# A change to a kernel

A Trainium2 kernel in Tile. Each change is traced through the code before it is run; then its result is given, and at the end why.

## The reference

~~~python
import numpy as np
import jax
import jax.numpy as jnp
def _softmax(x, axis=-1):
    return jax.nn.softmax(x, axis=axis)
def _gelu(x):
    return jax.nn.gelu(x, approximate=True)
def _silu(x):
    return jax.nn.silu(x)
def _sigmoid(x):
    return jax.nn.sigmoid(x)
def _layernorm(x, axis=-1, eps=1e-05):
    m = jnp.mean(x, axis=axis, keepdims=True)
    v = jnp.var(x, axis=axis, keepdims=True)
    return (x - m) / jnp.sqrt(v + eps)
def _scatter_add(tgt, idx, src, axis=0):
    return tgt.at[idx].add(src)
def _segment_sum(src, seg, n):
    return jax.ops.segment_sum(src, seg, n)
kernel_name = 'mk_xattn_seq_d1_seqx_r4_95ed9b'
def setup_inputs(seed: int=0):
    np.random.seed(seed)
    _w = jnp.asarray
    def _rec_inputs():
        import jax
        import jax.numpy as jnp
        _rk = jax.random.key(seed)
        x = 7.22e-05 + 1 * jax.random.normal(jax.random.fold_in(_rk, 1), (4, 512, 512), jnp.float32)
        _lenS = 512 - jax.random.randint(jax.random.fold_in(_rk, 7), (4,), 0, max(1, 512 // 4) + 1, jnp.int32)
        _lenS2 = 512 - jax.random.randint(jax.random.fold_in(_rk, 8), (4,), 0, max(1, 512 // 4) + 1, jnp.int32)
        _ctx_2048P = jax.random.normal(jax.random.fold_in(_rk, 11), (4, 16, 512), jnp.float32)
        _ctx_2048c = jax.random.dirichlet(jax.random.fold_in(_rk, 511), 0.3 * jnp.ones((16,), jnp.float32), (4, 512))
        _ctx_2048t = jnp.einsum('bsk,bkd->bsd', _ctx_2048c, _ctx_2048P)
        _ctx_2048t = _ctx_2048t * jax.lax.rsqrt(jnp.mean(jnp.square(_ctx_2048t)) + 1e-12) * 0.953939
        ctx_2048 = 2.81802e-05 + 1.00001 * (_ctx_2048t + 0.3 * jax.random.normal(jax.random.fold_in(_rk, 611), (4, 512, 512), jnp.float32))
        _validS = jnp.arange(512)[None, :] < _lenS[:, None]
        _validS2 = jnp.arange(512)[None, :] < _lenS2[:, None]
        _causal = jnp.tril(jnp.ones((512, 512), dtype=bool))
        mask_BxS2_bf1 = jnp.ones((4, 512), dtype=bool)
        return (x, ctx_2048, mask_BxS2_bf1)
    x, ctx_2048, mask_BxS2_bf1 = _rec_inputs()
    def _L0_xattn_setup():
        import jax, jax.numpy as jnp
        import numpy as np
        D = 512
        H = 16
        HD = D // H
        INNER = 4 * D
        EPS = 1e-05
        def layer_norm(x, w, b):
            mu = jnp.mean(x, axis=-1, keepdims=True)
            var = jnp.mean(jnp.square(x - mu), axis=-1, keepdims=True)
            return (x - mu) * jax.lax.rsqrt(var + EPS) * w + b
        key = jax.random.key(seed)
        ks = jax.random.split(key, 12)
        B, LQ, LK = (4, 256, 512)
        std = 0.02
        inp = {'hidden_states': jax.random.normal(ks[0], (B, LQ, D), jnp.float32), 'encoder_hidden_states': jax.random.normal(ks[1], (B, LK, D), jnp.float32), 'encoder_attention_mask': jnp.ones((B, LK), dtype=bool), 'ln1_w': jnp.ones((D,), jnp.float32), 'ln1_b': jnp.zeros((D,), jnp.float32), 'q_w': jax.random.normal(ks[2], (D, D), jnp.float32) * std, 'q_b': jnp.zeros((D,), jnp.float32), 'k_w': jax.random.normal(ks[3], (D, D), jnp.float32) * std, 'k_b': jnp.zeros((D,), jnp.float32), 'v_w': jax.random.normal(ks[4], (D, D), jnp.float32) * std, 'v_b': jnp.zeros((D,), jnp.float32), 'cproj_w': jax.random.normal(ks[5], (D, D), jnp.float32) * std, 'cproj_b': jnp.zeros((D,), jnp.float32), 'ln2_w': jnp.ones((D,), jnp.float32), 'ln2_b': jnp.zeros((D,), jnp.float32), 'fc_w': jax.random.normal(ks[6], (D, INNER), jnp.float32) * std, 'fc_b': jnp.zeros((INNER,), jnp.float32), 'proj_w': jax.random.normal(ks[7], (INNER, D), jnp.float32) * std, 'proj_b': jnp.zeros((D,), jnp.float32)}
        return inp
    _L0_xattn_all = _L0_xattn_setup()
    _L0_xattn_in = {k: v for k, v in _L0_xattn_all.items() if k in ('ln1_w', 'ln1_b', 'q_w', 'q_b', 'k_w', 'k_b', 'v_w', 'v_b', 'cproj_w', 'cproj_b', 'ln2_w', 'ln2_b', 'fc_w', 'fc_b', 'proj_w', 'proj_b')}
    del _L0_xattn_all
    return {'x': x, 'ctx_2048': ctx_2048, 'mask_BxS2_bf1': mask_BxS2_bf1, 'L0_xattn_ln1_w': _L0_xattn_in['ln1_w'], 'L0_xattn_ln1_b': _L0_xattn_in['ln1_b'], 'L0_xattn_q_w': _L0_xattn_in['q_w'], 'L0_xattn_q_b': _L0_xattn_in['q_b'], 'L0_xattn_k_w': _L0_xattn_in['k_w'], 'L0_xattn_k_b': _L0_xattn_in['k_b'], 'L0_xattn_v_w': _L0_xattn_in['v_w'], 'L0_xattn_v_b': _L0_xattn_in['v_b'], 'L0_xattn_cproj_w': _L0_xattn_in['cproj_w'], 'L0_xattn_cproj_b': _L0_xattn_in['cproj_b'], 'L0_xattn_ln2_w': _L0_xattn_in['ln2_w'], 'L0_xattn_ln2_b': _L0_xattn_in['ln2_b'], 'L0_xattn_fc_w': _L0_xattn_in['fc_w'], 'L0_xattn_fc_b': _L0_xattn_in['fc_b'], 'L0_xattn_proj_w': _L0_xattn_in['proj_w'], 'L0_xattn_proj_b': _L0_xattn_in['proj_b']}
def reference(x, ctx_2048, mask_BxS2_bf1, L0_xattn_ln1_w, L0_xattn_ln1_b, L0_xattn_q_w, L0_xattn_q_b, L0_xattn_k_w, L0_xattn_k_b, L0_xattn_v_w, L0_xattn_v_b, L0_xattn_cproj_w, L0_xattn_cproj_b, L0_xattn_ln2_w, L0_xattn_ln2_b, L0_xattn_fc_w, L0_xattn_fc_b, L0_xattn_proj_w, L0_xattn_proj_b):
    import jax
    import jax.numpy as jnp
    def _L0_xattn_ref(hidden_states, encoder_hidden_states, encoder_attention_mask, ln1_w, ln1_b, q_w, q_b, k_w, k_b, v_w, v_b, cproj_w, cproj_b, ln2_w, ln2_b, fc_w, fc_b, proj_w, proj_b):
        import jax, jax.numpy as jnp
        import numpy as np
        D = 512
        H = 16
        HD = D // H
        INNER = 4 * D
        EPS = 1e-05
        def layer_norm(x, w, b):
            mu = jnp.mean(x, axis=-1, keepdims=True)
            var = jnp.mean(jnp.square(x - mu), axis=-1, keepdims=True)
            return (x - mu) * jax.lax.rsqrt(var + EPS) * w + b
        B, LQ, _ = hidden_states.shape
        LK = encoder_hidden_states.shape[1]
        residual = hidden_states
        x = layer_norm(hidden_states, ln1_w, ln1_b)
        q = (x @ q_w + q_b).reshape(B, LQ, H, HD).transpose(0, 2, 1, 3)
        k = (encoder_hidden_states @ k_w + k_b).reshape(B, LK, H, HD).transpose(0, 2, 1, 3)
        v = (encoder_hidden_states @ v_w + v_b).reshape(B, LK, H, HD).transpose(0, 2, 1, 3)
        scale = 1.0 / np.sqrt(HD).astype(np.float32)
        scores = jnp.einsum('bhqd,bhkd->bhqk', q, k) * scale
        mask = encoder_attention_mask[:, None, None, :]
        mask_value = jnp.finfo(scores.dtype).min
        scores = jnp.where(mask, scores, mask_value)
        attn = jax.nn.softmax(scores, axis=-1)
        out = jnp.einsum('bhqk,bhkd->bhqd', attn, v)
        out = out.transpose(0, 2, 1, 3).reshape(B, LQ, D)
        out = out @ cproj_w + cproj_b
        hidden = out + residual
        residual = hidden
        y = layer_norm(hidden, ln2_w, ln2_b)
        y = jax.nn.gelu(y @ fc_w + fc_b, approximate=True)
        y = y @ proj_w + proj_b
        return residual + y
    x = _L0_xattn_ref(x, ctx_2048, mask_BxS2_bf1, L0_xattn_ln1_w, L0_xattn_ln1_b, L0_xattn_q_w, L0_xattn_q_b, L0_xattn_k_w, L0_xattn_k_b, L0_xattn_v_w, L0_xattn_v_b, L0_xattn_cproj_w, L0_xattn_cproj_b, L0_xattn_ln2_w, L0_xattn_ln2_b, L0_xattn_fc_w, L0_xattn_fc_b, L0_xattn_proj_w, L0_xattn_proj_b)
    return x
_drawn_inputs = setup_inputs
def setup_inputs(seed=0):
    import zlib
    import numpy as np
    out = dict(_drawn_inputs(seed))
    spreads = {'L0_xattn_ln1_w': (1.0, 0.6),
     'L0_xattn_ln1_b': (0.0, 0.8),
     'L0_xattn_q_b': (0.0, 0.8),
     'L0_xattn_k_b': (0.0, 0.8),
     'L0_xattn_v_b': (0.0, 0.1),
     'L0_xattn_cproj_b': (0.0, 0.1),
     'L0_xattn_ln2_w': (1.0, 0.2),
     'L0_xattn_ln2_b': (0.0, 0.342),
     'L0_xattn_fc_b': (0.0, 0.1),
     'L0_xattn_proj_b': (0.0, 0.1)}
    factors = {'L0_xattn_q_w': 7.391, 'L0_xattn_k_w': 7.323}
    for name, (base, spread) in spreads.items():
        noise = np.random.default_rng([zlib.crc32(name.encode()), seed]).standard_normal(out[name].shape)
        drawn = base * np.exp(spread * noise) if base else spread * noise
        out[name] = jnp.asarray(drawn.astype(out[name].dtype))
    for name, factor in factors.items():
        out[name] = (out[name] * factor).astype(out[name].dtype)
    return out
~~~

## The kernel

This version passes the check below. Parts that the changes do not touch are left out, as marked.

~~~python
from contextlib import ExitStack
import numpy as np
import concourse.bass as bass
import concourse.tile as tile
from concourse import mybir
from concourse.bass import ts
from concourse.masks import make_identity
from concourse._compat import with_exitstack
F32 = mybir.dt.float32
U8 = mybir.dt.uint8
AF = mybir.ActivationFunctionType
ALU = mybir.AluOpType
PSUM = bass.MemoryType.PSUM
FMAX = float(np.finfo(np.float32).max)
EPS = 1e-5
P = 128
B, L, D, H = 4, 512, 512, 16
HD = D // H
INNER = 4 * D
NT = L // P
ND = D // P
NG = ND
HG = H // NG
NF = INNER // P
NQ = 4
FQ = NF // NQ
NI = P // HD
NW = B * NG
AHEAD = 3
SPLIT = 1
FIRST = 2
LAG = 4
IN_G = (1, 3, 5, 7)
IN_XE = (25, 27, 29, 31)
AT = {u: (u - 5) // 2 for u in (5, 7, 9, 11, 13, 15, 17, 19, 53, 55, 57, 59, 61, 63)}
BY_ACT = ((1, 1), (1, 2))
NORM_ACT = BY_ACT + ((2, 0),)
MW = 8
WARM = 9
PW = 2 * NT * HG * HD
LN1W, LN1B, QB, KB, LN2W, LN2B, FCB = 0, 4, 8, 12, 16, 20, 24
NVEC = 24 + NF
@with_exitstack
def xattn_block(ctx: ExitStack, tc: tile.TileContext, x, encT, mask, q_w, k_w, v_w, c_w, fc_w, p_w, vecs, rows, out):
    nc = tc.nc
    scale = float(np.float32(1.0) / np.sqrt(HD).astype(np.float32))
    def pools(stack, **bufs):
        return [stack.enter_context(tc.tile_pool(name=n, bufs=k)) for n, k in bufs.items()]
    const, keep, hids, tiles, small = pools(ctx, const=1, keep=1, hids=6, tiles=4, small=4)
    dram = ctx.enter_context(tc.tile_pool(name="dram", bufs=1, space=bass.MemoryType.DRAM))
    ps_acc = ctx.enter_context(tc.tile_pool(name="ps_acc", bufs=4, space=PSUM))
    att = ctx.enter_context(ExitStack())
    one, two, five = pools(att, one=1, two=2, five=5)
    ps_sc = att.enter_context(tc.tile_pool(name="ps_sc", bufs=1, space=PSUM))
    ctx.enter_context(tc.manual_schedule())
    ident = const.tile([P, P], F32, tag="ident", name="ident")
    vec = const.tile([P, NVEC], F32, tag="vec", name="vec")
    row = const.tile([P, 3, D], F32, tag="row", name="row")
    m8 = one.tile([P, L], U8, tag="m8", name="m8")
    nhalf = const.tile([P, NT], F32, tag="nhalf", name="nhalf")
    qb = const.tile([P, NG], F32, tag="qb", name="qb")
    wc = one.tile([P, ND, D], F32, tag="wc", name="wc")
    xe = one.tile([P, NI * (PW + 2 * HD)], F32, tag="xe", name="xe")
    gt = const.tile([P, NI * (PW + 2 * HD)], F32, tag="gt", name="gt")
    eT, xT = (xe[:, i * ND * L : (i + 1) * ND * L].rearrange("p (d l) -> p d l", d=ND) for i in range(2))
    gT = [gt[:, i * FQ * L : (i + 1) * FQ * L].rearrange("p (k l) -> p k l", k=FQ) for i in range(2)]
    pbt = const.tile([P, NF * D], F32, tag="pbt", name="pbt")
    ptt = const.tile([P, 3 * (NF // 2) * (D // 2)], F32, tag="ptt", name="ptt")
    pb = pbt.rearrange("p (c i n) -> p c i n", c=NF // 2, i=2)
    pt = ptt.rearrange("p (s c n) -> p s c n", s=3, c=NF // 2)
    ys = const.tile([P, 3, 2, L // 2], F32, tag="ys", name="ys")
    wsum = const.tile([P, 2, 3, 2, P], F32, tag="wsum", name="wsum")
    def k_q(w, i):
        n = w % 4 * 2 + i
        return pbt[:, n * D : (n + 1) * D]
    def mlp_w(n):
        n = n % MW + MW
        return pbt[:, n * D : (n + 1) * D]
    def score_tile():
        n = count[2] % 6
        count[2] += 1
        n = n // 2 * 4 + n % 2
        return ptt[:, n * D : (n + 1) * D]
    def score_pair():
        n = (count[2] - 1) % 6 // 2 * 4
        return ptt[:, n * D : (n + 2) * D]
    def kqv_w(w, i):
        n = 4 * i + 2 + w % 2
        return ptt[:, n * D : (n + 1) * D].rearrange("p (d f) -> p d f", d=ND)
    S = {}
    count = [0, 0, 0, 0, 0]
    Q = [nc.sync]
    def acc_tile(name):
        return ps_acc.tile([P, D], F32, tag="acc", name=name)
    def ln_stat(key, t, src):
        if t == 0:
            S["mv", key] = small.tile([P, NT, 2], F32, tag="mv", name=f"mv{key[0]}_{key[1]}")
        st = small.tile([P, 6], F32, tag="st", name=f"st{key[0]}_{key[1]}_{t}")
        nc.vector.bn_stats(st, src)
        nc.vector.bn_aggr(S["mv", key][:, t, :], st)
    def ln_rs(key):
        ve = small.tile([P, NT], F32, tag="ve", name=f"ve{key[0]}_{key[1]}")
        nc.gpsimd.tensor_scalar(ve, S["mv", key][:, :, 1], EPS, 1.0, ALU.add, ALU.mult)
        rs = small.tile([P, NT], F32, tag="rs", name=f"rs{key[0]}_{key[1]}")
        nc.gpsimd.tensor_tensor(rs, ve, nhalf, ALU.pow)
        S["rs", key] = rs
        if key in NORM_ACT:
            nm = small.tile([P, NT], F32, tag="nm", name=f"nm{key[0]}_{key[1]}")
            nc.gpsimd.tensor_tensor(nm, S["mv", key][:, :, 0], rs, ALU.mult)
            nc.gpsimd.tensor_scalar(nm, nm, -1.0, 0.0, ALU.mult, ALU.add)
            S["nm", key] = nm
    def ln_norm(key, t, dst, src):
        if key in NORM_ACT:
            nc.scalar.activation(
                dst, src, AF.Identity, bias=S["nm", key][:, t : t + 1], scale=S["rs", key][:, t : t + 1]
            )
            return
        nc.vector.tensor_scalar(
            dst, src, S["mv", key][:, t, 0:1], S["rs", key][:, t : t + 1], ALU.subtract, ALU.mult
        )
    def ln_turn(key, d, xn, dst):
        w, bi = (LN1W, LN1B) if key[0] == 1 else (LN2W, LN2B)
        tp = acc_tile(f"tp{key[0]}_{key[1]}_{d}")
        for t in range(NT):
            nc.tensor.transpose(tp[:, ts(t, P)], xn[t][:, ts(d, P)], ident)
        wd, bd = vec[:, w + d : w + d + 1], vec[:, bi + d : bi + d + 1]
        if d in (1, 2) and key not in BY_ACT:
            nc.vector.tensor_scalar(dst[:, d, :], tp, wd, bd, ALU.mult, ALU.add)
        else:
            nc.scalar.activation(dst[:, d, :], tp, AF.Identity, bias=bd, scale=wd)
    def queue(b):
        return Q[0] if b else nc.sync
    def load_enc(b):
        for d in range(ND):
            queue(b).dma_start(out=eT[:, d, :], in_=encT[b, ts(d, P), :])
    def load_x(b):
        S["xn", b] = [tiles.tile([P, D], F32, tag="xn", name=f"xn1_{b}_{t}") for t in range(NT)]
        for t in range(NT):
            queue(b).dma_start(out=S["xn", b][t], in_=x[b, ts(t, P), :])
    def ln1(b, part):
        xn = S["xn", b]
        for t in range(NT):
            if part == 2:
                ln_norm((1, b), t, xn[t], xn[t])
            elif t // 2 == part:
                ln_stat((1, b), t, xn[t])
        if part == 1:
            ln_rs((1, b))
    def ln1_turn(b, d):
        ln_turn((1, b), d, S["xn", b], xT)
    def load_mask(b, queue):
        queue.dma_start(out=m8, in_=mask[b : b + 1, :].broadcast_to([P, L]))
    def make_mb(b):
        mb = one.tile([P, L], F32, tag="mb", name=f"mb_{b}")
        nc.vector.tensor_scalar(mb, m8, 0.0, FMAX, ALU.is_equal, ALU.mult)
        if b + 1 < B:
            load_mask(b + 1, nc.gpsimd)
        S["mb", b] = mb
    def load_w(w, queue=None, names=("wk", "wq", "wv")):
        if w >= NW:
            return
        g = w % NG
        for i, (n, src) in enumerate((("wk", k_w), ("wq", q_w), ("wv", v_w))):
            if n in names:
                S[n, w] = kqv_w(w, i)
                (queue or Q[0]).dma_start(out=S[n, w], in_=src[:, g, :, :])
    def prep_k(w):
        b, g = divmod(w, NG)
        kT = k_q(w, 0)
        acc = acc_tile(f"acck_{w}")
        for d in range(ND):
            nc.tensor.matmul(acc, S["wk", w][:, d, :], eT[:, d, :], start=(d == 0), stop=(d == ND - 1))
        load_w(w + 2, names=("wk",))
        nc.scalar.activation(kT, acc, AF.Identity, bias=vec[:, KB + g : KB + g + 1], scale=1.0)
        S["kT", w] = kT
    def prep_q(w):
        b, g = divmod(w, NG)
        qT = k_q(w, 1)
        acc = acc_tile(f"accq_{w}")
        for d in range(ND):
            nc.tensor.matmul(acc, S["wq", w][:, d, :], xT[:, d, :], start=(d == 0), stop=(d == ND - 1))
        load_w(w + 2, names=("wq",))
        nc.scalar.activation(qT, acc, AF.Identity, bias=qb[:, g : g + 1], scale=-scale)
        S["qT", w] = qT
    def prep_v(w):
        b = w // NG
        v = five.tile([P, NT, P], F32, tag="v", name=f"v_{w}")
        acc = acc_tile(f"accv_{w}")
        for t in range(NT):
            for d in range(ND):
                nc.tensor.matmul(
                    acc[:, ts(t, P)], eT[:, d, ts(t, P)], S["wv", w][:, d, :],
                    start=(d == 0), stop=(d == ND - 1),
                )
        load_w(w + 2, names=("wv",))
        nc.scalar.copy(v, acc.rearrange("p (t f) -> p t f", t=NT))
        S["v", w] = v
        if w:
            v_bias(w)
    def v_bias(w):
        v, bias = S["v", w], row[:, 2, ts(w % NG, P)]
        nc.gpsimd.tensor_tensor(v, v, bias[:, None, :].broadcast_to([P, NT, P]), ALU.add)
    def scores(w, qt):
        if qt == 0:
            S["sums", w] = small.tile([P, NT, HG], F32, tag="sums", name=f"sums_{w}")
        qT, kT, sums = S["qT", w], S["kT", w], S["sums", w]
        sc = ps_sc.tile([P, HG, L], F32, tag="sc", name=f"sc_{w}_{qt}")
        for h in range(HG):
            r = slice(h * HD, (h + 1) * HD)
            nc.tensor.matmul(sc[:, h, :], qT[r, ts(qt, P)], kT[r, :], start=True, stop=True)
        for h in range(HG):
            s = score_tile()
            mn = small.tile([P, 1], F32, tag="mn", name=f"mn_{w}_{qt}_{h}")
            nc.vector.tensor_tensor_reduce(
                out=s, in0=sc[:, h, :], in1=S["mb", w // NG], scale=1.0, scalar=FMAX,
                op0=ALU.add, op1=ALU.min, accum_out=mn,
            )
            nc.scalar.activation(s, s, AF.Exp, bias=mn, scale=-1.0, accum_out=sums[:, qt, h : h + 1])
            if h % 2:
                S["ps", w, qt, h // 2] = score_pair()
    def turn(w, qt):
        half, q = divmod(qt, 2)
        if q == 0:
            S["tb", w, half] = two.tile([P, NI, PW + 2 * HD], F32, tag="tb", name=f"tb_{w}_{half}")
        tb = S["tb", w, half]
        tv = tb[:, :, :PW].rearrange("p j (a t h q) -> p a h t j q", a=2, t=NT, h=HG)
        two_heads = [(tv[:, q, 2 * k : 2 * k + 2], S["ps", w, qt, k]) for k in range(HG // 2)]
        for k in range(HG // 2 - q):
            nc.vector.transpose(*two_heads[k])
        if q == 0:
            return
        rs = small.tile([P, 2, HG], F32, tag="rsum", name=f"rsum_{w}_{half}")
        nc.vector.reciprocal(rs, S["sums", w][:, 2 * half : 2 * half + 2, :])
        rr = one.tile([P, 2, HG, HD], F32, tag="rr", name=f"rr_{w}_{half}")
        nc.scalar.copy(rr, rs[:, :, :, None].broadcast_to([P, 2, HG, HD]))
        nc.vector.transpose(*two_heads[-1])
        nc.vector.transpose(
            tb[:, :, PW:].rearrange("p j (a q) -> p a j q", a=2), rr.rearrange("p a h d -> p (a h d)")
        )
        waiting.append((w, half))
        if w < NW - 1 or half == 0:
            exchange()
    waiting, held = [], []
    def exchange():
        while waiting:
            w, half = waiting[0]
            if 2 * w + half not in IN_G + IN_XE:
                if held:
                    return
                held.append((w, half))
            waiting.pop(0)
            copies(w, half)
    def copies(w, half):
        tb = S["tb", w, half]
        pair = 2 * w + half
        if pair in IN_G or pair in IN_XE:
            pT = (gt if pair in IN_G else xe).rearrange("p (i n) -> p i n", i=NI)
        else:
            pT = one.tile([P, NI, PW + 2 * HD], F32, tag="pT", name=f"pT_{w}_{half}")
        for d in range(NI):
            for i in (0, 2, 1, 3):
                j = (i + d) % NI
                q = nc.scalar if w == NW - 1 and half and i % 2 else nc.sync
                q.dma_start(out=pT[ts(j, HD), i], in_=tb[ts(i, HD), j])
        S["pT", w, half] = pT
    def attend(w, half):
        b, g = divmod(w, NG)
        if g == 0 and half == 0:
            S["oT", b] = one.tile([P, NG, L], F32, tag="oT", name=f"oT_{b}")
        v, pT = S["v", w], S["pT", w, half]
        av = acc_tile(f"av_{w}_{half}")
        o = S["oT", b][:, g, ts(half, 2 * P)]
        shape, kw = "p (a i q) -> p a i q", dict(a=2, i=NI)
        pv = pT[:, :, :PW].rearrange("p i (a t h q) -> p t h a i q", a=2, t=NT, h=HG)
        p = [[pv[:, t, h] for h in range(HG)] for t in range(NT)]
        r = pT[:, :, PW:].rearrange("p i (a q) -> p a i q", a=2)
        for t in range(NT):
            for h in range(HG):
                nc.tensor.matmul(
                    av[ts(h, HD), : 2 * P].rearrange(shape, **kw), v[:, t, ts(h, HD)], p[t][h],
                    start=(t == 0), stop=(t == NT - 1),
                )
        o, a = o.rearrange(shape, **kw), av[:, : 2 * P].rearrange(shape, **kw)
        nc.vector.tensor_tensor(o, a, r, ALU.mult)
        if (w, half) in held:
            held.remove((w, half))
        exchange()
    def add_row(h, i):
        nc.gpsimd.tensor_tensor(h, h, row[:, i, :], ALU.add)
    def stays(b, t):
        return b == 0 or b == SPLIT and t < 2
    def load_h(b, *ts_):
        if ("xa", b) not in S:
            S["xa", b] = dram.tile([L, D], F32, tag=f"xa{b}", name=f"xa{b}")
        for t in ts_:
            if b == B - 1:
                S["h", b, t] = k_q(t // 2, t % 2)
            else:
                pool, tag = (hids, "hid") if stays(b, t) else (tiles, "xn")
                S["h", b, t] = pool.tile([P, D], F32, tag=tag, name=f"h_{b}_{t}")
            Q[0].dma_start(out=S["h", b, t], in_=x[b, ts(t, P), :])
            if stays(b, t):
                S["hid", b, t] = S["h", b, t]
    def c_bias(b):
        for t in range(NT):
            add_row(S["h", b, t], 0)
    def cproj(b, t):
        h = S["h", b, t]
        acc = acc_tile(f"accc_{b}_{t}")
        for g in range(NG):
            nc.tensor.matmul(acc, S["oT", b][:, g, ts(t, P)], wc[:, g, :], start=(g == 0), stop=(g == NG - 1))
        nc.vector.tensor_tensor(h, acc, h, ALU.add)
        if not stays(b, t):
            (nc.sync if b == B - 1 else nc.gpsimd).dma_start(out=S["xa", b][ts(t, P), :], in_=h)
    def load_xn(b):
        for t in range(NT):
            S["h", b, t] = tiles.tile([P, D], F32, tag="xn", name=f"hn_{b}_{t}")
            Q[0].dma_start(out=S["h", b, t], in_=S["xa", b][ts(t, P), :])
    def load_hid(b, ts_):
        for t in ts_:
            if ("hid", b, t) not in S:
                S["hid", b, t] = hids.tile([P, D], F32, tag="hid", name=f"hid_{b}_{t}")
            Q[0].dma_start(out=S["hid", b, t], in_=S["xa", b][ts(t, P), :])
        for t in ts_:
            add_row(S["hid", b, t], 1)
    def stat2(b, t):
        ln_stat((2, b), t, S["h", b, t])
    def norm2(b, t):
        h = S["h", b, t]
        y = tiles.tile([P, D], F32, tag="xn", name=f"xn2_{b}_{t}") if stays(b, t) else h
        S.setdefault(("yn", b), {})[t] = y
        ln_norm((2, b), t, y, h)
    def proj_bias(b):
        for t in range(NT):
            if stays(b, t):
                add_row(S["hid", b, t], 1)
    def ln2_turn(b, d):
        if d == 0:
            S["yT", b] = keep.tile([P, ND, L], F32, tag="yT", name=f"yT_{b}")
        ln_turn((2, b), d, S["yn", b], S["yT", b])
# ... lines 341 to 349 left out
    def load_mlp():
        while count[0] < len(weights) and (count[0] < MW or weights[count[0] - MW][3] < count[1]):
            name, b, f, _ = weights[count[0]]
            w = mlp_w(count[0])
            if name == "fc":
                w = w.rearrange("p (d f) -> p d f", d=ND)
            Q[0].dma_start(out=w, in_=fc_w[:, f, :, :] if name == "fc" else p_w[ts(f, P), :])
            S[name + "w", b, f] = w
            count[0] += 1
    NP = NF // 2
    HL = L // 2
    def sub(o, x0, x1, engine=None):
        (engine or nc.vector).tensor_tensor(o, x0, x1, ALU.subtract)
    def add(engine, o, x0, x1):
        engine.tensor_tensor(o, x0, x1, ALU.add)
    def a_sums(a11, a12, a21, a22, s1, s2, s3, s4, engine=None):
        add(engine or nc.vector, s1, a21, a22)
        sub(s3, a11, a21, engine)
        sub(s2, s1, a11, engine)
        sub(s4, a12, s2, engine)
    def b_sums(b11, b12, b21, b22, t1, t2, t3, t4):
        sub(t1, b12, b11)
        sub(t2, b22, t1)
        sub(t3, b22, b12)
        sub(t4, b21, t2)
    def y_blocks(b):
        return [S["yT", b][:, 2 * k : 2 * k + 2, j * HL : (j + 1) * HL] for k in range(2) for j in range(2)]
    def y_sums(b):
        y11, y12, y21, y22 = y_blocks(b)
        e = nc.vector if b else nc.gpsimd
        sub(ys[:, 0], y12, y11)
        sub(ys[:, 1], y22, ys[:, 0])
        sub(y12, y22, y12, e)
        sub(ys[:, 2], y21, ys[:, 1], e)
    def acc_half(name):
        return acc_tile(name).rearrange("p (i l) -> p i l", i=2)
    def fc_seven(b, c, g, a, s, half):
        y11, t3, y21, y22 = y_blocks(b)
        t1, t2, t4 = (ys[:, i] for i in range(3))
        s1, s2, s3, s4 = s
        q1, q26 = (acc_half(f"{n}_{b}_{c}") for n in ("q1", "q26"))
        q57, q34 = (half(f"{n}_{b}_{c}") for n in ("q57", "q34"))
        p1 = small.tile([P, HL], F32, tag="p1", bufs=1, name=f"p1_{b}_{c}")
        g = g.rearrange("p i (j l) -> p (i j) l", j=2)
        def product(o, x, y):
            for k in range(2):
                nc.tensor.matmul(o, x[:, k], y[:, k], start=(k == 0), stop=(k == 1))
# ... lines 397 to 414 left out
    def raw_pair(b, c):
        return [S["fcw", b, 2 * c + i] for i in range(2)]
    def fc_sums():
        while count[3] < len(fc_pairs) and count[3] < count[4] + 2:
            b, c = fc_pairs[count[3]]
            if ("fcw", b, 2 * c + 1) not in S:
                return
            x, y = raw_pair(b, c)
            s = wsum[:, count[3] % 2]
            a_sums(x[:, :2], x[:, 2:], y[:, :2], y[:, 2:], s[:, 0], s[:, 1], y[:, :2], s[:, 2], nc.gpsimd)
            S["ws", b, c] = s[:, 0], s[:, 1], y[:, :2], s[:, 2]
            count[3] += 1
    def fc(b, f):
        q, k = divmod(f, FQ)
        acc = acc_tile(f"accf_{b}_{f}")
        for d in range(ND):
            nc.tensor.matmul(acc, S["fcw", b, f][:, d, :], S["yT", b][:, d, :], start=(d == 0), stop=(d == ND - 1))
        nc.scalar.activation(
            gT[q % 2][:, k, :], acc, AF.Gelu_apprx_tanh, bias=vec[:, FCB + f : FCB + f + 1], scale=1.0
        )
        count[1] += 1
        load_mlp()
    def fc_by_pair(b, c):
        q, k = divmod(2 * c, FQ)
        fc_seven(b, c, gT[q % 2][:, k : k + 2, :], raw_pair(b, c), S["ws", b, c], acc_half)
        count[1] += 2
        count[4] += 1
        load_mlp()
        fc_sums()
    def proj(b, q, t):
        acc = acc_tile(f"accp_{b}_{q}_{t}")
        for k in range(FQ):
            nc.tensor.matmul(
                acc, gT[q % 2][:, k, ts(t, P)], S["pw", b, q * FQ + k], start=(k == 0), stop=(k == FQ - 1)
            )
        h = S["hid", b, t]
        nc.vector.tensor_tensor(h, acc, h, ALU.add)
        if q == NQ - 1:
            (nc.gpsimd if b == 0 else nc.sync).dma_start(out=out[b, ts(t, P), :], in_=h)
        count[1] += 1
        load_mlp()
        fc_sums()
    wa = [gt[:, i * 2048 : i * 2048 + 1024].rearrange("p (i d f) -> p i d f", i=2, d=ND) for i in range(2)]
    ws = [gt[:, i * 2048 + 1024 : i * 2048 + 2048].rearrange("p (i k f) -> p i k f", i=4, k=2) for i in range(2)]
    def load_wa(c):
        for i in range(2):
            nc.sync.dma_start(out=wa[c % 2][:, i], in_=fc_w[:, 2 * c + i, :, :])
    def sum_wa(c):
        a = wa[c % 2]
        a_sums(a[:, 0, :2], a[:, 0, 2:], a[:, 1, :2], a[:, 1, 2:], *(ws[c % 2][:, i] for i in range(4)))
    def p_sums(c):
        c = slice(c, c + 2)
        b11, b12, b21, b22 = (pb[:, c, k, j * HL : (j + 1) * HL] for k in range(2) for j in range(2))
        b_sums(b11, b12, b21, b22, pt[:, 0, c], pt[:, 1, c], b12, pt[:, 2, c])
    def last_mlps():
        last, = pools(ctx, last=1)
        ps_last = ctx.enter_context(tc.tile_pool(name="ps_last", bufs=4, space=PSUM))
        ga = last.tile([P, NP, 2, L], F32, tag="ga", name="ga")
        gs = last.tile([P, 3, NP, HL], F32, tag="gs", name="gs")
        hl = last.tile([P, NT, D], F32, tag="hl", name="hl")
        for t in range(NT):
            S["hid", SPLIT + 1, t] = hl[:, t]
        p1p, u2p, u3p = (last.tile([P, 2, HL], F32, tag=n, name=n) for n in ("p1p", "u2p", "u3p"))
        p1s = last.tile([P, 2, P], F32, tag="p1s", name="p1s")
        tt = last.tile([P, 4, 3, NP // 2, P], F32, tag="tt", name="tt")
        w_more = wsum.rearrange("p a s k f -> p (a s k) f")
        x_more = [
            gt[:, n : n + NP // 2 * P].rearrange("p (c n) -> p c n", c=NP // 2) for n in (1024, 1536, 3072)
        ]
        def more(i):
            return [w_more[:, 4 * n : 4 * n + 4] if i == 4 else tt[:, i, n] for n in range(3)]
        def quarters(m):
            return [m[:, i * NP // 2 : (i + 1) * NP // 2, ts(j, P)] for i in range(2) for j in range(2)]
        def w_sums(i, w):
            w11, w12, w21, w22 = quarters(w)
            t1, t2, t4 = more(i)
            return [lambda o=o, x=x, y=y: sub(o, x, y) for o, x, y in (
                (t1, w12, w11), (t2, w22, t1), (w12, w22, w12), (t4, w21, t2)
            )]
        def x_sums(x, free):
            x11, x21, x12, x22 = quarters(x)
            s1, s2, s4 = free if isinstance(free, list) else quarters(free)[:3]
            add(nc.vector, s1, x21, x22)
            sub(s2, s1, x11)
            sub(x21, x11, x21)
            sub(s4, x12, s2, nc.gpsimd)
        def forty_nine(b, name, o, x, w, free, i):
# ... lines 502 to 506 left out
            r57, r34 = (
                ps_last.tile([P, 4, P], F32, tag="half", name=f"{n}{name}_{b}") for n in ("r57", "r34")
# ... lines 509 to 511 left out
            def product(r, x, w):
                for c in range(NP // 2):
                    nc.tensor.matmul(r, x[:, c], w[:, c], start=(c == 0), stop=(c == NP // 2 - 1))
# ... lines 515 to 526 left out
        def half_tile(name):
            return ps_last.tile([P, 2, HL], F32, tag="half", name=name)
        def g_sums(c):
            c = slice(c, c + 2)
            a11, a12, a21, a22 = (ga[:, c, k, j * HL : (j + 1) * HL] for j in range(2) for k in range(2))
            a_sums(a11, a12, a21, a22, gs[:, 0, c], gs[:, 1, c], a21, gs[:, 2, c])
        def fc_pair(b, c, sums):
            sums()
            fc_seven(b, c, ga[:, c], [wa[c % 2][:, i] for i in range(2)],
                     [ws[c % 2][:, i] for i in range(4)], half_tile)
        def project(b, pairs, sums, turns, middle):
            g11, g12, g21, g22 = (ga[:, :, k, j * HL : (j + 1) * HL] for j in range(2) for k in range(2))
            b11, b12, b21, b22 = (pb[:, :, k, j * HL : (j + 1) * HL] for k in range(2) for j in range(2))
            t1, t2, t3, t4 = pt[:, 0], pt[:, 1], b12, pt[:, 2]
            s1, s2, s3, s4 = gs[:, 0], gs[:, 1], g21, gs[:, 2]
            def product(o, a, w, ts_=range(2)):
                for t in ts_:
                    for c in pairs:
                        nc.tensor.matmul(
                            o[:, t], a[:, c, ts(t, P)], w[:, c], start=(c == pairs[0]), stop=(c == pairs[-1])
                        )
            def hid(i, j, t):
                return S["hid", b, 2 * i + t][:, j * HL : (j + 1) * HL]
            def join(engine, i, j, src):
                for t in range(2):
                    add(engine, hid(i, j, t), src[:, t], hid(i, j, t))
            def store(i, j):
                for t in range(2):
                    nc.sync.dma_start(out=out[b, ts(2 * i + t, P), j * HL : (j + 1) * HL], in_=hid(i, j, t))
# ... lines 556 to 627 left out
        half = FIRST * FQ // 2
# ... lines 629 to 633 left out
        def split(n):
            for _ in range(n):
                to_split.pop(0)()
        for b, pairs, new in (
            (SPLIT, range(half, NP), range(half)), (SPLIT + 1, range(NP), ()), (SPLIT + 2, range(NP), ())
        ):
            for c in pairs:
                def sums(b=b, c=c):
                    if c + 1 < NP:
                        sum_wa(c + 1)
                    split(splits.get((b, c), 0))
# ... lines 645 to 663 left out
            g_sums(NP - 2)
            def sums(b=b, new=new):
                for c in new[::2]:
                    p_sums(c)
                if b + 1 < B:
                    load_hid(b + 1, range(NT))
            def turns(b=b):
                if b + 1 < B:
                    run(turns2(b + 1))
                if b == SPLIT:
                    load_xn(B - 1)
            def middle(b=b):
                if b + 1 < B:
                    y_sums(b + 1)
                    sum_wa(0)
            project(b, pairs, sums, turns, middle)
    CHAIN, TURN = 3.4, 0.5
    def do(fn):
        return [(0.0, fn)]
    def A(w):
        if w >= NW:
            return []
        return [
            (CHAIN, lambda: prep_k(w)),
            (CHAIN, lambda: prep_q(w)),
            (CHAIN, lambda: prep_v(w)),
        ]
    def C(b):
        return [(CHAIN, lambda t=t: cproj(b, t)) for t in range(NT)]
    def turns1(b):
        return [(TURN, lambda d=d: ln1_turn(b, d)) for d in range(ND)]
    def turns2(b):
        return [(TURN, lambda d=d: ln2_turn(b, d)) for d in range(ND)]
    def FC(b, q):
        if b < SPLIT:
            return [(2 * CHAIN * 7 / 8, lambda c=c: fc_by_pair(b, c)) for c in range(q * FQ // 2, (q + 1) * FQ // 2)]
        return [(CHAIN, lambda f=f: fc(b, f)) for f in range(q * FQ, (q + 1) * FQ)]
    def PJ(b, q):
        return [(CHAIN, lambda t=t: proj(b, q, t)) for t in range(NT)]
    def inputs(b):
        ln = [(0.0, lambda part=part: ln1(b, part)) for part in range(3)]
        return do(lambda: load_x(b)), ln, turns1(b), do(lambda: load_enc(b))
    def run(work, budget=None):
        spent = 0.0
        while work and (budget is None or spent + work[0][0] / 2 <= budget):
            cost, fn = work.pop(0)
            fn()
            spent += cost
        return spent
# ... lines 713 to 715 left out
    nc.gpsimd.memset(nhalf, -0.5)
    load_enc(0)
    load_w(0, nc.sync, ("wv",))
    load_x(0)
    load_w(1, nc.sync, ("wk",))
    load_w(0, nc.sync, ("wq",))
    warm = acc_tile("warm")
    for _ in range(WARM):
        nc.tensor.matmul(warm[:, :P], ident, ident, start=True, stop=True)
    nc.sync.dma_start(out=row, in_=rows[None, :, :].broadcast_to([P, 3, D]))
    load_mask(0, nc.sync)
    load_w(1, nc.sync, ("wv", "wq"))
    load_mlp()
    for part in range(3):
        ln1(0, part)
    prep_k(0)
    prep_v(0)
    prep_k(1)
    run(turns1(0))
    x1, x2, x3, x4 = inputs(1)
    run(x1)
    load_h(0, *range(NT))
    nc.sync.dma_start(out=wc, in_=c_w)
    make_mb(0)
    nc.vector.tensor_scalar(qb, vec[:, QB : QB + NG], 0.0, -scale, ALU.add, ALU.mult)
    prep_q(0)
    v_bias(0)
    first = [[] for _ in range(NW)]
    later = [[] for _ in range(NW)]
    k2, q2, v2 = A(2)
    k3, q3, v3 = A(3)
    k4, q4, v4 = A(4)
    k5, q5, v5 = A(5)
    k6, q6, v6 = A(6)
    first[0] = (
        [(CHAIN, lambda: prep_v(1))], [v2, k2] + x2[:1], [k3, (CHAIN, lambda: (prep_v(3), load_enc(1)))] + x2[1:2],
        [(CHAIN, lambda: prep_q(1))]
    )
    first[1] = [q2] + x2[2:], [k4], [v4], [q3]
    first[2] = x3[:2] + [k5], x3[2:], [v5], [q4]
    first[3] = [q5], [k6], [v6], [q6] + do(lambda: c_bias(0))
    mlp = []
    for p in range(SPLIT):
        mlp += FC(p, 0) + FC(p, 1) + PJ(p, 0) + FC(p, 2) + PJ(p, 1) + FC(p, 3) + PJ(p, 2) + PJ(p, 3)
    mlp += FC(SPLIT, 0) + FC(SPLIT, 1) + PJ(SPLIT, 0) + PJ(SPLIT, 1)
    def some(n):
        taken = []
        while n > 0:
            n -= 1 if mlp[0][0] == CHAIN else 2
            taken.append(mlp.pop(0))
        assert n == 0
        return taken
    def hid_(b, *ts_):
        return do(lambda: load_hid(b, ts_))
    def h_(b, *ts_):
        return do(lambda: load_h(b, *ts_))
    def cb(b):
        return do(lambda: c_bias(b))
    def pb_(b):
        return do(lambda: proj_bias(b))
    def rs(b):
        return do(lambda: ln_rs((2, b)))
    def stat(b, *ts_):
        return do(lambda: [stat2(b, t) for t in ts_])
    def norm(b, *ts_):
        return do(lambda: [norm2(b, t) for t in ts_])
    x1, x2, x3, x4 = inputs(2)
    k, q, v = A(7)
    c, t2 = C(0), turns2(0)
    first[4] = x1 + [k, q, v] + x4
    later[4] = c[:1] + x2[:1] + c[1:2] + x2[1:2] + c[2:3] + x2[2:] + c[3:]
    k, q, v = A(8)
    first[5] = (
        [k] + stat(0, 0, 1, 2, 3) + rs(0) + do(fc_sums) + x3 + norm(0, 0, 1, 2, 3) + [v], [q] + t2 + do(lambda: y_sums(0)), some(2) + pb_(0), some(2)
    )
    k, q, v = A(9)
    x1, x2, x3, x4 = inputs(3)
    first[6] = [k, q] + some(4) + [v] + x1
    k, q, v = A(10)
    first[7] = [k, q] + x2[:1] + some(2) + x2[1:2] + some(2) + [v]
    k, q, v = A(11)
    first[8] = h_(1, 0, 1) + x2[2:] + [k, q] + x3[:2] + some(2) + x3[2:3] + [v] + x3[3:] + h_(1, 2, 3) + x4
    later[8] = cb(1) + C(1)
    k, q, v = A(12)
    first[9] = [q] + some(2) + [k] + some(2) + [v]
    k, q, v = A(13)
    first[10] = [k, q] + some(4) + [v]
    k, q, v = A(14)
    t2 = turns2(1)
    first[11] = (
        [k, q] + stat(1, 0, 1, 2, 3) + rs(1), some(2) + norm(1, 0, 1, 2, 3), some(1) + t2[:2] + [v],
        t2[2:] + pb_(1) + some(1) + h_(2, 2, 3, 0, 1)
    )
    k, q, v = A(15)
    c = C(2)
    first[12] = [k, q], cb(2) + [v], c[:2], c[2:]
    first[13] = some(1), some(1) + stat(2, 0, 1), some(1) + stat(2, 2, 3) + rs(2), some(2)
    first[14] = some(1) + norm(2, 0, 1), some(1) + norm(2, 2, 3), some(2), some(1)
    first[15] = hid_(1, 2, 3) + some(1), some(1), some(1), some(2)
    for w in range(NW):
        if w and w % NG == 0:
            make_mb(w // NG)
        work, rest = first[w], later[w]
        by_unit = isinstance(work, tuple)
        share = 0 if by_unit else sum(c for c, _ in work + rest) / NT
        due = 0.0
        for qt in range(NT):
            u = w * NT + qt
            pair = AT.get(u, (u - LAG) // 2 if u >= LAG and u % 2 == 0 else None)
            if pair in AT.values() and u not in AT:
                pair = None
            if pair is not None:
                attend(*divmod(pair, 2))
            scores(w, qt)
            turn(w, qt)
            if by_unit:
                run(work[qt])
                continue
            if qt == 2:
                work, rest = work + rest, []
            due += share / 2
            due -= run(work, due)
            due += share / 2
            due -= run(work, due)
        if not by_unit:
            run(work + rest)
    exchange()
    first_c = FIRST * FQ // 2
    load_h(B - 1, *range(NT))
    c_bias(B - 1)
    run(some(2))
    attend(NW - 1, 0)
    run(some(2))
    load_wa(first_c)
    run(some(2))
    p_sums(first_c)
    attend(NW - 1, 1)
    run(mlp)
    load_wa(first_c + 1)
    sum_wa(first_c)
    c = C(B - 1)
    run(c[:2])
    p_sums(first_c + 2)
    run(c[2:])
    att.close()
    last_mlps()
def kernel(**inputs):
# ... lines 863 to 865 left out
    def chunks(v):
        return v.reshape(-1, P).T
    def by_partition(w):
        return np.ascontiguousarray(w.reshape(-1, P, w.shape[1]).transpose(1, 0, 2))
    def by_chunk(w):
        return np.ascontiguousarray(w.reshape(-1, P, w.shape[1] // P, P).transpose(1, 2, 0, 3))
# ... lines 872 to 888 left out
    args = [
        nc.dram_tensor(n, v.shape, mybir.dt.from_np(v.dtype), kind="ExternalInput").ap() for n, v in arrays.items()
    ]
    args.append(nc.dram_tensor("out_dram", (B, L, D), F32, kind="ExternalOutput").ap())
# ... lines 893 to 897 left out
~~~

## The check

Each version is built for the chip and then run in the instruction-level simulator with its race detector on. The run must end, and the outputs must be finite and agree with the reference within bounds. A version can fail by a data race, a semaphore race, a deadlock, NaN or inf, wrong values, a read of memory that it has not written, or a refusal by the build. The simulator fills memory that was never written with NaN and refuses most reads of bytes that still belong to an earlier tile. Tile gives a tile its slot at its first write; tiles of one tag take their slots in the order in which the code first writes them, while other ready work may be reordered; a deadlock over slots is found when the kernel is built.

## Change 1, to the kernel above

~~~diff
--- before.py
+++ after.py
@@ -26,13 +26,10 @@
 FQ = NF // NQ
 NI = P // HD
 NW = B * NG
-AHEAD = 3
 SPLIT = 1
 FIRST = 2
-LAG = 4
 IN_G = (1, 3, 5, 7)
 IN_XE = (25, 27, 29, 31)
-AT = {u: (u - 5) // 2 for u in (5, 7, 9, 11, 13, 15, 17, 19, 53, 55, 57, 59, 61, 63)}
 BY_ACT = ((1, 1), (1, 2))
 NORM_ACT = BY_ACT + ((2, 0),)
 MW = 8
@@ -48,10 +45,9 @@
         return [stack.enter_context(tc.tile_pool(name=n, bufs=k)) for n, k in bufs.items()]
     const, keep, hids, tiles, small = pools(ctx, const=1, keep=1, hids=6, tiles=4, small=4)
     dram = ctx.enter_context(tc.tile_pool(name="dram", bufs=1, space=bass.MemoryType.DRAM))
-    ps_acc = ctx.enter_context(tc.tile_pool(name="ps_acc", bufs=4, space=PSUM))
     att = ctx.enter_context(ExitStack())
     one, two, five = pools(att, one=1, two=2, five=5)
-    ps_sc = att.enter_context(tc.tile_pool(name="ps_sc", bufs=1, space=PSUM))
+    banks = [att.enter_context(tc.tile_pool(name="ps_att", bufs=8, space=PSUM))]
     ctx.enter_context(tc.manual_schedule())
     ident = const.tile([P, P], F32, tag="ident", name="ident")
     vec = const.tile([P, NVEC], F32, tag="vec", name="vec")
@@ -91,7 +87,7 @@
     count = [0, 0, 0, 0, 0]
     Q = [nc.sync]
     def acc_tile(name):
-        return ps_acc.tile([P, D], F32, tag="acc", name=name)
+        return banks[-1].tile([P, D], F32, tag="acc", name=name)
     def ln_stat(key, t, src):
         if t == 0:
             S["mv", key] = small.tile([P, NT, 2], F32, tag="mv", name=f"mv{key[0]}_{key[1]}")
@@ -201,62 +197,68 @@
         v, bias = S["v", w], row[:, 2, ts(w % NG, P)]
         nc.gpsimd.tensor_tensor(v, v, bias[:, None, :].broadcast_to([P, NT, P]), ALU.add)
     def scores(w, qt):
-        if qt == 0:
-            S["sums", w] = small.tile([P, NT, HG], F32, tag="sums", name=f"sums_{w}")
-        qT, kT, sums = S["qT", w], S["kT", w], S["sums", w]
-        sc = ps_sc.tile([P, HG, L], F32, tag="sc", name=f"sc_{w}_{qt}")
+        qT, kT = S["qT", w], S["kT", w]
+        S["sc", w, qt] = [acc_tile(f"sc_{w}_{qt}_{h}") for h in range(HG)]
         for h in range(HG):
             r = slice(h * HD, (h + 1) * HD)
-            nc.tensor.matmul(sc[:, h, :], qT[r, ts(qt, P)], kT[r, :], start=True, stop=True)
-        for h in range(HG):
+            nc.tensor.matmul(S["sc", w, qt][h], qT[r, ts(qt, P)], kT[r, :], start=True, stop=True)
+    def soften(w, qt, *heads):
+        for h in heads:
             s = score_tile()
-            mn = small.tile([P, 1], F32, tag="mn", name=f"mn_{w}_{qt}_{h}")
+            mn = small.tile([P, 1], F32, tag="mn", bufs=2 * HG, name=f"mn_{w}_{qt}_{h}")
             nc.vector.tensor_tensor_reduce(
-                out=s, in0=sc[:, h, :], in1=S["mb", w // NG], scale=1.0, scalar=FMAX,
+                out=s, in0=S["sc", w, qt][h], in1=S["mb", w // NG], scale=1.0, scalar=FMAX,
                 op0=ALU.add, op1=ALU.min, accum_out=mn,
             )
-            nc.scalar.activation(s, s, AF.Exp, bias=mn, scale=-1.0, accum_out=sums[:, qt, h : h + 1])
+            nc.scalar.activation(s, s, AF.Exp, bias=mn, scale=-1.0, accum_out=S["sums", w][:, qt, h : h + 1])
             if h % 2:
                 S["ps", w, qt, h // 2] = score_pair()
-    def turn(w, qt):
-        half, q = divmod(qt, 2)
-        if q == 0:
-            S["tb", w, half] = two.tile([P, NI, PW + 2 * HD], F32, tag="tb", name=f"tb_{w}_{half}")
-        tb = S["tb", w, half]
+    def turn(w, qt, k):
+        tb = S["tb", w, qt // 2]
         tv = tb[:, :, :PW].rearrange("p j (a t h q) -> p a h t j q", a=2, t=NT, h=HG)
-        two_heads = [(tv[:, q, 2 * k : 2 * k + 2], S["ps", w, qt, k]) for k in range(HG // 2)]
-        for k in range(HG // 2 - q):
-            nc.vector.transpose(*two_heads[k])
-        if q == 0:
-            return
+        nc.vector.transpose(tv[:, qt % 2, 2 * k : 2 * k + 2], S["ps", w, qt, k])
+    def block(w, half, fill):
+        q0, q1 = 2 * half, 2 * half + 1
+        if half == 0:
+            S["sums", w] = small.tile([P, NT, HG], F32, tag="sums", name=f"sums_{w}")
+        tb = S["tb", w, half] = two.tile([P, NI, PW + 2 * HD], F32, tag="tb", name=f"tb_{w}_{half}")
+        scores(w, q0)
+        scores(w, q1)
+        soften(w, q0, 0, 1, 2, 3)
+        soften(w, q1, 0, 1)
+        turn(w, q0, 0)
+        soften(w, q1, 2, 3)
+        fill(0)
+        turn(w, q0, 1)
+        turn(w, q1, 0)
+        fill(1)
         rs = small.tile([P, 2, HG], F32, tag="rsum", name=f"rsum_{w}_{half}")
         nc.vector.reciprocal(rs, S["sums", w][:, 2 * half : 2 * half + 2, :])
         rr = one.tile([P, 2, HG, HD], F32, tag="rr", name=f"rr_{w}_{half}")
         nc.scalar.copy(rr, rs[:, :, :, None].broadcast_to([P, 2, HG, HD]))
-        nc.vector.transpose(*two_heads[-1])
+        turn(w, q1, 1)
         nc.vector.transpose(
             tb[:, :, PW:].rearrange("p j (a q) -> p a j q", a=2), rr.rearrange("p a h d -> p (a h d)")
         )
         waiting.append((w, half))
         if w < NW - 1 or half == 0:
             exchange()
-    waiting, held = [], []
+        fill(2)
+    waiting, held = [], {}
+    def target(w, half):
+        pair = 2 * w + half
+        return "gt" if pair in IN_G else "xe" if pair in IN_XE else "pT"
     def exchange():
-        while waiting:
-            w, half = waiting[0]
-            if 2 * w + half not in IN_G + IN_XE:
-                if held:
-                    return
-                held.append((w, half))
-            waiting.pop(0)
+        while waiting and target(*waiting[0]) not in held:
+            w, half = waiting.pop(0)
+            held[target(w, half)] = w, half
             copies(w, half)
     def copies(w, half):
-        tb = S["tb", w, half]
-        pair = 2 * w + half
-        if pair in IN_G or pair in IN_XE:
-            pT = (gt if pair in IN_G else xe).rearrange("p (i n) -> p i n", i=NI)
+        tb, to = S["tb", w, half], target(w, half)
+        if to == "pT":
+            pT = one.tile([P, NI, PW + 2 * HD], F32, tag="pT", name=f"pT_{w}_{half}")
         else:
-            pT = one.tile([P, NI, PW + 2 * HD], F32, tag="pT", name=f"pT_{w}_{half}")
+            pT = (gt if to == "gt" else xe).rearrange("p (i n) -> p i n", i=NI)
         for d in range(NI):
             for i in (0, 2, 1, 3):
                 j = (i + d) % NI
@@ -282,8 +284,7 @@
                 )
         o, a = o.rearrange(shape, **kw), av[:, : 2 * P].rearrange(shape, **kw)
         nc.vector.tensor_tensor(o, a, r, ALU.mult)
-        if (w, half) in held:
-            held.remove((w, half))
+        del held[target(w, half)]
         exchange()
     def add_row(h, i):
         nc.gpsimd.tensor_tensor(h, h, row[:, i, :], ALU.add)
@@ -468,6 +469,7 @@
         b_sums(b11, b12, b21, b22, pt[:, 0, c], pt[:, 1, c], b12, pt[:, 2, c])
     def last_mlps():
         last, = pools(ctx, last=1)
+        banks.append(ctx.enter_context(tc.tile_pool(name="ps_acc", bufs=4, space=PSUM)))
         ps_last = ctx.enter_context(tc.tile_pool(name="ps_last", bufs=4, space=PSUM))
         ga = last.tile([P, NP, 2, L], F32, tag="ga", name="ga")
         gs = last.tile([P, 3, NP, HL], F32, tag="gs", name="gs")
@@ -740,20 +742,6 @@
     nc.vector.tensor_scalar(qb, vec[:, QB : QB + NG], 0.0, -scale, ALU.add, ALU.mult)
     prep_q(0)
     v_bias(0)
-    first = [[] for _ in range(NW)]
-    later = [[] for _ in range(NW)]
-    k2, q2, v2 = A(2)
-    k3, q3, v3 = A(3)
-    k4, q4, v4 = A(4)
-    k5, q5, v5 = A(5)
-    k6, q6, v6 = A(6)
-    first[0] = (
-        [(CHAIN, lambda: prep_v(1))], [v2, k2] + x2[:1], [k3, (CHAIN, lambda: (prep_v(3), load_enc(1)))] + x2[1:2],
-        [(CHAIN, lambda: prep_q(1))]
-    )
-    first[1] = [q2] + x2[2:], [k4], [v4], [q3]
-    first[2] = x3[:2] + [k5], x3[2:], [v5], [q4]
-    first[3] = [q5], [k6], [v6], [q6] + do(lambda: c_bias(0))
     mlp = []
     for p in range(SPLIT):
         mlp += FC(p, 0) + FC(p, 1) + PJ(p, 0) + FC(p, 2) + PJ(p, 1) + FC(p, 3) + PJ(p, 2) + PJ(p, 3)
@@ -779,66 +767,74 @@
         return do(lambda: [stat2(b, t) for t in ts_])
     def norm(b, *ts_):
         return do(lambda: [norm2(b, t) for t in ts_])
+    ahead, fills = {}, {}
+    def put(p, *work, before=()):
+        work = [item for part in work for item in part]
+        ahead[p] = list(before)
+        fills[p] = work
+    k2, q2, v2 = A(2)
+    k3, q3, v3 = A(3)
+    k4, q4, v4 = A(4)
+    k5, q5, v5 = A(5)
+    k6, q6, v6 = A(6)
+    put(0, [(CHAIN, lambda: prep_v(1)), v2, k2], x2[:1])
+    put(1, [k3, (0.0, lambda: prep_q(1)), (CHAIN, lambda: (prep_v(3), load_enc(1)))], x2[1:2])
+    put(2, [q2], x2[2:], [k4])
+    put(3, [q3, v4])
+    put(4, x3[:2], [k5], x3[2:])
+    put(5, [v5, q4])
+    put(6, [q5, k6])
+    put(7, [v6, q6], cb(0))
     x1, x2, x3, x4 = inputs(2)
     k, q, v = A(7)
     c, t2 = C(0), turns2(0)
-    first[4] = x1 + [k, q, v] + x4
-    later[4] = c[:1] + x2[:1] + c[1:2] + x2[1:2] + c[2:3] + x2[2:] + c[3:]
+    put(8, x1, [k, q, v], x4)
+    put(9, c[:1], x2[:1], c[1:2], x2[1:2], stat(0, 0), c[2:3], x2[2:], stat(0, 1), c[3:], x3, stat(0, 2, 3), rs(0))
     k, q, v = A(8)
-    first[5] = (
-        [k] + stat(0, 0, 1, 2, 3) + rs(0) + do(fc_sums) + x3 + norm(0, 0, 1, 2, 3) + [v], [q] + t2 + do(lambda: y_sums(0)), some(2) + pb_(0), some(2)
-    )
+    put(10, [k], do(fc_sums), [v], t2, do(lambda: y_sums(0)), [q], before=norm(0, 0, 1, 2, 3))
+    put(11, some(2), pb_(0), some(2))
     k, q, v = A(9)
     x1, x2, x3, x4 = inputs(3)
-    first[6] = [k, q] + some(4) + [v] + x1
+    put(12, [k, q], some(2))
+    put(13, some(2), [v], x1)
     k, q, v = A(10)
-    first[7] = [k, q] + x2[:1] + some(2) + x2[1:2] + some(2) + [v]
+    put(14, [k, q], x2[:1], some(2))
+    put(15, x2[1:2], some(2), [v])
     k, q, v = A(11)
-    first[8] = h_(1, 0, 1) + x2[2:] + [k, q] + x3[:2] + some(2) + x3[2:3] + [v] + x3[3:] + h_(1, 2, 3) + x4
-    later[8] = cb(1) + C(1)
+    put(16, h_(1, 0, 1), x2[2:], [k, q], x3[:2], some(2), x3[2:3])
+    put(17, [v], x3[3:], h_(1, 2, 3), x4, cb(1), C(1))
     k, q, v = A(12)
-    first[9] = [q] + some(2) + [k] + some(2) + [v]
+    put(18, [q], some(2), [k])
+    put(19, some(2), [v])
     k, q, v = A(13)
-    first[10] = [k, q] + some(4) + [v]
+    put(20, [k, q], some(2))
+    put(21, some(2), [v])
     k, q, v = A(14)
     t2 = turns2(1)
-    first[11] = (
-        [k, q] + stat(1, 0, 1, 2, 3) + rs(1), some(2) + norm(1, 0, 1, 2, 3), some(1) + t2[:2] + [v],
-        t2[2:] + pb_(1) + some(1) + h_(2, 2, 3, 0, 1)
-    )
+    put(22, [k, q], stat(1, 0, 1, 2, 3), rs(1), some(2), norm(1, 0, 1, 2, 3))
+    put(23, some(1), [v], t2, pb_(1), some(1), h_(2, 2, 3, 0, 1))
     k, q, v = A(15)
     c = C(2)
-    first[12] = [k, q], cb(2) + [v], c[:2], c[2:]
-    first[13] = some(1), some(1) + stat(2, 0, 1), some(1) + stat(2, 2, 3) + rs(2), some(2)
-    first[14] = some(1) + norm(2, 0, 1), some(1) + norm(2, 2, 3), some(2), some(1)
-    first[15] = hid_(1, 2, 3) + some(1), some(1), some(1), some(2)
-    for w in range(NW):
-        if w and w % NG == 0:
+    put(24, [k, q], cb(2), [v])
+    put(25, c)
+    put(26, some(2), stat(2, 0, 1))
+    put(27, some(1), stat(2, 2, 3), rs(2), some(2))
+    put(28, some(1), norm(2, 0, 1), some(1), norm(2, 2, 3))
+    put(29, some(3))
+    put(30, hid_(1, 2, 3), some(2))
+    put(31, some(3))
+    due = {p: (p - 2,) for p in range(10, 2 * NW)}
+    due |= {p: (p - 3,) for p in range(3, 9)} | {9: (6, 7)}
+    for p in range(2 * NW):
+        w, half = divmod(p, 2)
+        if half == 0 and w and w % NG == 0:
             make_mb(w // NG)
-        work, rest = first[w], later[w]
-        by_unit = isinstance(work, tuple)
-        share = 0 if by_unit else sum(c for c, _ in work + rest) / NT
-        due = 0.0
-        for qt in range(NT):
-            u = w * NT + qt
-            pair = AT.get(u, (u - LAG) // 2 if u >= LAG and u % 2 == 0 else None)
-            if pair in AT.values() and u not in AT:
-                pair = None
-            if pair is not None:
-                attend(*divmod(pair, 2))
-            scores(w, qt)
-            turn(w, qt)
-            if by_unit:
-                run(work[qt])
-                continue
-            if qt == 2:
-                work, rest = work + rest, []
-            due += share / 2
-            due -= run(work, due)
-            due += share / 2
-            due -= run(work, due)
-        if not by_unit:
-            run(work + rest)
+        run(ahead[p])
+        for pair in due.get(p, ()):
+            attend(*divmod(pair, 2))
+        def fill(n, work=fills[p]):
+            run(work, CHAIN if n < 2 else None)
+        block(w, half, fill)
     exchange()
     first_c = FIRST * FQ // 2
     load_h(B - 1, *range(NT))
~~~

### Trace

1. Hunks in order.
 - Constants `AHEAD`, `LAG` and `AT` go.
 - PSUM: `ps_acc` (4 banks) and `ps_sc` (one 4-bank slot) become one pool `ps_att`, `bufs=8`, held in `att`; `acc_tile` draws from `banks[-1]`.
 - `scores` makes four one-bank tiles of tag `acc`; `soften` does the minimum and the exponential; `mn` gets 8 slots; `turn` handles one pair of heads.
 - `block` does two query tiles with three fills.
 - `held` becomes a dict keyed by `target` (`gt`, `xe`, `pT`); `attend` deletes its key.
 - `last_mlps` opens a new 4-bank `ps_acc`.
 - The schedule becomes 32 `put` entries, `ahead`, `fills` and `due`.

2. PSUM space. An `acc` tile is 512 fp32, 2 KiB, one bank. During attention 8 slots fill all 8 banks. `att.close()` precedes `last_mlps()`, where 4 + 4 banks are opened and `banks.append` redirects `acc_tile`. No `acc_tile` call lies between the two. Fits.

3. Can eight score tiles starve the PE? `scores(w, q0)` and `scores(w, q1)` write eight tiles with no other `acc` tile between them. Each waits for a tile whose reader was traced earlier: `tp`, `acck`, `accq`, `accv`, `av`, `accc`, `accf` and `accp` are read in the function that makes them, and the previous scores are all read by that block's `soften` calls. `warm` has no reader, only PE writes, so its release follows them. The readers in `fc_seven` are partly left out; it makes four tiles per call and previously ran with exactly four slots. No printed wait points forward.

4. Row tiles. Heads use partitions 0, 32, 64, 96 of `qT`/`kT`, hence different row tiles. The Trainium skill forbids two row tiles writing one bank at once. Each head now has its own tile, so its own bank, and a bank returns only after the `tensor_tensor_reduce` that read it. That instruction still has one PSUM input, `in0`, with `mb` in SBUF. Closed.

5. Score buffers: six slots, three pairs, while a block makes four pairs. For p=0: q0 heads 0,1 in pair 0; 2,3 in pair 1; q1 heads 0,1 in pair 2; then `turn(w, q0, 0)` reads pair 0 before `soften(w, q1, 2, 3)` writes pair 0 again. `turn(w, q0, 1)` reads pair 1, `turn(w, q1, 0)` pair 2, and `turn(w, q1, 1)` pair 0. Block 1 starts at count 8, pair 1, already turned. Counts stay even at each pair, so `score_pair` names the right base. The weights sit at blocks 2,3,6,7,10,11 of `ptt`, disjoint from 0,1,4,5,8,9.

6. Could `tb` (two slots) deadlock because `copies(p-2)` is traced after block p?
 - p0: copies 0 to `pT`. p1: copies 1 to `gt`. p2: `pT` held, 2 waits.
 - p3: `attend` 0 frees `pT`, copies 2; block 3 waits on `gt`. p4: `attend` 1, copies 3; block 4 needs tb2, already copied.
 - p5 to p8 likewise copy 4, 5, 6, 7 before their blocks. p9: `attend` 6 leads to copies 8, then `attend` 7 frees `gt`; block 9 needs tb7, copied at p8.
 - p10: `attend` 8, copies 9; block 10 needs tb8. This repeats until p25: `attend` 23, copies 24, block 25 copies straight to `xe`.
 - p26: `attend` 24, block 26 copies at once. p27: `attend` 25 frees `xe`. p31: `attend` 29; the final `exchange()` copies 31 to free `xe`.
 Every `attend` finds its `S["pT"]` and its `held` key, including 30 and 31 after the loop. The question closes on `attend` for the pairs of `due[p]` before `block`.

7. Shared memory under `gt` and `xe`. The last `gt` pair, 7, is read at p9; the first fc is `some(2)` in `put(11)`. `copies(25)` overwrites `eT`/`xT`; their last readers k15, q15, v15 are in `put(24)`, and `fill(2)` drains that list with budget None. Both are traced in order.

8. Does every prep precede its use? q1 is in `put(1)` and scores for w=1 start at p2; q2 in `put(2)` for p4; q3 in `put(3)` for p6; k4 and q4 in `put(2)` and `put(5)` for p8; q6 in `put(7)` for p12; w=7 in `put(8)` for p14; w=15 in `put(24)` for p30. Reuse of `k_q` at w%4: k4 at p2 follows w0 (p0, p1); k6 at p6 follows w2; k12 at p18 follows w8; k15 at p24 follows w11. Good.
 `load_enc(1)` comes after v3, with k0 to k3 and v0 to v3 traced. `turns1(1)` at p4 follows q3. `load_enc(2)` follows v7 in p8; `turns1(2)` at p9 follows q7. In p16 q11 precedes `x3[:2]`; in p17 v11 precedes `x4`.

9. Slots of `v` (five): v5 at p5 needs v0's pairs 0 and 1, attended at p3 and p4. v6 at p7 needs pairs 2, 3 (p5, p6). v7 at p8 needs pairs 4, 5 (p7, p8). v8 at p10 needs 6, 7 (p9). Closed. `oT`: cproj(0) runs in p9's fill after `due[9]`; `attend` 8 makes the next `oT` at p10. C(1) in p17 precedes `attend` 16 at p18; C(2) in p25 precedes 24 at p26.

10. Slots of `xn` (four) and norm order. In p9 `stat(0, 0)` follows `c[:1]`, `stat(0, 1)` follows `c[1:2]`, `stat(0, 2, 3)` follows `c[3:]`, then `rs(0)`. `x3` has released the input tiles before `norm(0,...)` in `ahead[10]` takes four. `load_x(3)` in p13 follows `t2` of p10. `h_(1, 2, 3)` follows `x3[3:]`; norm(1) takes the other two slots in p22; `h_(2,...)` follows all of `t2` in p23. `mv`, `rs`, `nm` have four slots each and earlier keys are finished.

11. MLP count. The `some` calls from p11 to p23 sum to 26, p26 to p31 to 15, then 6, and `run(mlp)` takes the last of 48 units. Pairs lie at units 0-8, 12-16, 20-24, and all cuts to 24 are even, so `assert n == 0` holds. The last fc of batch 0 ends in p22, before `yT_1` in p23. Unit 32, fc(1,0), starts in p28, after those turns. `hid_(1, 2, 3)` in p30 follows the batch 0 stores (unit 32) and precedes proj(1), unit 40, in p31.

12. SBUF. `mn` grows by four slots padded to 32 bytes: +128 bytes. Bytes: const 93920, keep 8192, hids 12288, tiles 8192, small 2304; `one` 54784, `two` 34816, `five` 10240. Sum 224736, against 229376 active; before, 224608. The 16 KiB DMA scratch the Trainium skill mentions evidently is not taken, as the earlier sum already exceeded 212992 and built. About 4.5 KiB of the active size remains, before any scratch is taken off.

13. Other names. `AT` and `LAG` have no printed use left; `ps_acc` and `AHEAD` could only be met in the left-out lines. `cb`, `h_`, `hid_` are defined before the first `put`; all keys 0 to 31 exist. `make_mb` comes before the batch's first block and after the previous batch's reads.

14. Weighing: no step leaves a fault. The riskiest new access is the write of `tb` at block p into the slot of p-2, closed by `exchange()` inside `attend`, which issues those copies first; next is eight score banks at once, closed by readers traced earlier. A small doubt stays over SBUF and the unseen lines. The forecast is a pass.

Verdict before the run: it passes the check (chance of passing: 88 in 100).

### Result

The version passed the check.

## Why change 1 passed

A near version gave wrong values:

~~~text
output 0 (4, 512, 512): relative error 9.138e-02 (under 2e-2 is asked for); farthest at (0, 285, 241): 1.024275302886963 for 2.3853540420532227
~~~

From that version to this one:

~~~diff
--- before.py
+++ after.py
@@ -245,21 +245,19 @@
             exchange()
         fill(2)
-    waiting, held = [], []
+    waiting, held = [], {}
+    def target(w, half):
+        pair = 2 * w + half
+        return "gt" if pair in IN_G else "xe" if pair in IN_XE else "pT"
     def exchange():
-        while waiting:
-            w, half = waiting[0]
-            if 2 * w + half not in IN_G + IN_XE:
-                if held:
-                    return
-                held.append((w, half))
-            waiting.pop(0)
+        while waiting and target(*waiting[0]) not in held:
+            w, half = waiting.pop(0)
+            held[target(w, half)] = w, half
             copies(w, half)
     def copies(w, half):
-        tb = S["tb", w, half]
-        pair = 2 * w + half
-        if pair in IN_G or pair in IN_XE:
-            pT = (gt if pair in IN_G else xe).rearrange("p (i n) -> p i n", i=NI)
+        tb, to = S["tb", w, half], target(w, half)
+        if to == "pT":
+            pT = one.tile([P, NI, PW + 2 * HD], F32, tag="pT", name=f"pT_{w}_{half}")
         else:
-            pT = one.tile([P, NI, PW + 2 * HD], F32, tag="pT", name=f"pT_{w}_{half}")
+            pT = (gt if to == "gt" else xe).rearrange("p (i n) -> p i n", i=NI)
         for d in range(NI):
             for i in (0, 2, 1, 3):
@@ -287,6 +285,5 @@
         o, a = o.rearrange(shape, **kw), av[:, : 2 * P].rearrange(shape, **kw)
         nc.vector.tensor_tensor(o, a, r, ALU.mult)
-        if (w, half) in held:
-            held.remove((w, half))
+        del held[target(w, half)]
         exchange()
     def add_row(h, i):
~~~

The riskiest place is the single buffer `gt`, which pairs 1, 3, 5 and 7 share. `due |= {p: (p - 3,) for p in range(3, 9)}` traces `attend` of pair 1 at p=4, yet block 3 offers pair 3 to `exchange()` at p=3. Here `target(*waiting[0]) not in held` keeps pair 3 back until `del held[target(w, half)]` in pair 1's `attend`, and `exchange()` there issues the copies.

The near version skipped the hold for `IN_G + IN_XE`. By the code, block 3 copied pair 3 into `gt` before `attend` of pair 1 was traced; pairs 3 and 5 were overwritten by 5 and 7 likewise. Tile orders accesses as traced, so nothing raced: finite, wrong attention. The message's (0, 285, 241) is batch 0, row 285, in the second half that those pairs hold; it names no pair, so how much each of the three overwrites moved that element stays open.

`xe` was safe there: `attend` of 25, 27 and 29 precedes the copies of 27, 29 and 31.

In the kernel before the change, `AT` put `attend` of pair 1 at unit 7, ahead of the `turn` that offered pair 3.

The deciding rule comes from the code: a manually shared buffer holds whatever the trace order wrote last.

On a chip. No chip run of this version is shown, and a pass in the simulator leaves that open.

The trace in hindsight. The forecast was right. Step 6 decided it: its walk has block 3 wait on `gt` and pair 3 copied after `attend` 1 at p=4, which is exactly what the near version lost. It asked only about a `tb` deadlock, though, and never whether `gt` could be overwritten unread; step 14 names `tb` as the riskiest write. Step 7 covers `gt` only against the MLP. Recounted: 224736 bytes, 26 + 15 + 6 of 48 units, six score slots, and the `v` and `k_q` reuse all hold. Step 3 leaned on the partly left-out `fc_seven`, and step 12 on a guess about the DMA scratch. The pass settles both doubts for this build and simulator.

To carry over. When a change moves consumers later while several producers share one hand-assigned buffer, list for each reuse whether the old reader is traced before the new write, and find the line that holds that write back.
